# Expert loop of the mixture-of-experts stage handled two row tiles at a time, with shared transposed input, a shared fold bank and one gating multiply per pair

A Trainium2 kernel in raw Bass, reviewed for correctness before it was run.

## The reference

~~~python
import numpy as np
import jax
import jax.numpy as jnp
def _softmax(x, axis=-1):
    return jax.nn.softmax(x, axis=axis)
def _gelu(x):
    return jax.nn.gelu(x, approximate=True)
def _silu(x):
    return jax.nn.silu(x)
def _sigmoid(x):
    return jax.nn.sigmoid(x)
def _layernorm(x, axis=-1, eps=1e-05):
    m = jnp.mean(x, axis=axis, keepdims=True)
    v = jnp.var(x, axis=axis, keepdims=True)
    return (x - m) / jnp.sqrt(v + eps)
def _scatter_add(tgt, idx, src, axis=0):
    return tgt.at[idx].add(src)
def _segment_sum(src, seg, n):
    return jax.ops.segment_sum(src, seg, n)
kernel_name = 'mk_conv_attn_hybrid_d2_conv_nchw256_r4_36733f'
def setup_inputs(seed: int=0):
    np.random.seed(seed)
    _w = jnp.asarray
    def _rec_inputs():
        import jax
        import jax.numpy as jnp
        _gk = jax.random.key(seed)
        x = -0.000125 + 0.9999 * jax.random.normal(jax.random.fold_in(_gk, 1), (32, 64, 16, 16), jnp.float32)
        return x
    x = _rec_inputs()
    def _L0_conv_setup():
        import jax, jax.numpy as jnp
        from jax import lax
        import numpy as np
        K = 3
        PAD = 1
        STRIDE = 1
        key = jax.random.key(seed)
        ks = jax.random.split(key, 6)
        b, c, h, w = (32, 64, 16, 16)
        dim = 64
        x = jax.random.normal(ks[0], (b, c, h, w), dtype=jnp.float32)
        w1 = jax.random.normal(ks[1], (dim * K * K, dim), dtype=jnp.float32) * 0.02
        b1 = jax.random.normal(ks[2], (dim * K * K,), dtype=jnp.float32) * 0.02
        w2 = jax.random.normal(ks[3], (dim * K * K, dim), dtype=jnp.float32) * 0.02
        b2 = jax.random.normal(ks[4], (dim * K * K,), dtype=jnp.float32) * 0.02
        bias = jnp.zeros((dim,), dtype=jnp.float32)
        return {'x': x, 'w1': w1, 'b1': b1, 'w2': w2, 'b2': b2, 'bias': bias}
    _L0_conv_all = _L0_conv_setup()
    _L0_conv_in = {k: v for k, v in _L0_conv_all.items() if k in ('w1', 'b1', 'w2', 'b2', 'bias')}
    del _L0_conv_all
    def _L1_attn_setup():
        import jax, jax.numpy as jnp
        import numpy as np
        N_HASHES = 4
        N_BUCKETS = 8
        NUM_HEADS = 8
        LN_EPS = 1e-05
        def layer_norm(x, g, b):
            m = jnp.mean(x, axis=-1, keepdims=True)
            v = jnp.mean(jnp.square(x - m), axis=-1, keepdims=True)
            return (x - m) * jax.lax.rsqrt(v + LN_EPS) * g + b
        key = jax.random.key(seed)
        ks = jax.random.split(key, 8)
        B, N, C = (16, 2048, 64)
        dff = 4 * C
        w = 0.05
        return {'x': jax.random.normal(ks[0], (B, N, C), jnp.float32), 'rotations': jax.random.normal(ks[1], (1, C, N_HASHES, N_BUCKETS // 2), jnp.float32), 'norm1_g': jnp.ones((C,), jnp.float32), 'norm1_b': jnp.zeros((C,), jnp.float32), 'q_w': jax.random.normal(ks[2], (C, C), jnp.float32) * w, 'kv_w': jax.random.normal(ks[3], (C, 2 * C), jnp.float32) * w, 'norm2_g': jnp.ones((C,), jnp.float32), 'norm2_b': jnp.zeros((C,), jnp.float32), 'fc1_w': jax.random.normal(ks[4], (C, dff), jnp.float32) * w, 'fc1_b': jnp.zeros((dff,), jnp.float32), 'fc2_w': jax.random.normal(ks[5], (dff, C), jnp.float32) * w, 'fc2_b': jnp.zeros((C,), jnp.float32)}
    _L1_attn_all = _L1_attn_setup()
    _L1_attn_in = {k: v for k, v in _L1_attn_all.items() if k in ('rotations', 'norm1_g', 'norm1_b', 'q_w', 'kv_w', 'norm2_g', 'norm2_b', 'fc1_w', 'fc1_b', 'fc2_w', 'fc2_b')}
    del _L1_attn_all
    def _L1_ffn_setup():
        import jax, jax.numpy as jnp
        import numpy as np
        N_EXPERTS = 8
        TOP_K = 2
        key = jax.random.key(seed)
        ks = jax.random.split(key, 5)
        B, T, C, E, H = (8, 512, 64, 8, 682)
        scale = 1.0 / np.sqrt(C)
        return {'x': jax.random.normal(ks[0], (B, T, C), dtype=jnp.float32), 'router_w': jax.random.normal(ks[1], (E, C), dtype=jnp.float32) * scale, 'w1': jax.random.normal(ks[2], (E, H, C), dtype=jnp.float32) * scale, 'w2': jax.random.normal(ks[3], (E, C, H), dtype=jnp.float32) * (1.0 / np.sqrt(H)), 'w3': jax.random.normal(ks[4], (E, H, C), dtype=jnp.float32) * scale}
    _L1_ffn_all = _L1_ffn_setup()
    _L1_ffn_in = {k: v for k, v in _L1_ffn_all.items() if k in ('router_w', 'w1', 'w2', 'w3')}
    del _L1_ffn_all
    return {'x': x, 'L0_conv_w1': _L0_conv_in['w1'], 'L0_conv_b1': _L0_conv_in['b1'], 'L0_conv_w2': _L0_conv_in['w2'], 'L0_conv_b2': _L0_conv_in['b2'], 'L0_conv_bias': _L0_conv_in['bias'], 'L1_attn_rotations': _L1_attn_in['rotations'], 'L1_attn_norm1_g': _L1_attn_in['norm1_g'], 'L1_attn_norm1_b': _L1_attn_in['norm1_b'], 'L1_attn_q_w': _L1_attn_in['q_w'], 'L1_attn_kv_w': _L1_attn_in['kv_w'], 'L1_attn_norm2_g': _L1_attn_in['norm2_g'], 'L1_attn_norm2_b': _L1_attn_in['norm2_b'], 'L1_attn_fc1_w': _L1_attn_in['fc1_w'], 'L1_attn_fc1_b': _L1_attn_in['fc1_b'], 'L1_attn_fc2_w': _L1_attn_in['fc2_w'], 'L1_attn_fc2_b': _L1_attn_in['fc2_b'], 'L1_ffn_router_w': _L1_ffn_in['router_w'], 'L1_ffn_w1': _L1_ffn_in['w1'], 'L1_ffn_w2': _L1_ffn_in['w2'], 'L1_ffn_w3': _L1_ffn_in['w3']}
def reference(x, L0_conv_w1, L0_conv_b1, L0_conv_w2, L0_conv_b2, L0_conv_bias, L1_attn_rotations, L1_attn_norm1_g, L1_attn_norm1_b, L1_attn_q_w, L1_attn_kv_w, L1_attn_norm2_g, L1_attn_norm2_b, L1_attn_fc1_w, L1_attn_fc1_b, L1_attn_fc2_w, L1_attn_fc2_b, L1_ffn_router_w, L1_ffn_w1, L1_ffn_w2, L1_ffn_w3):
    import jax
    import jax.numpy as jnp
    def _L0_conv_ref(x, w1, b1, w2, b2, bias):
        import jax, jax.numpy as jnp
        from jax import lax
        import numpy as np
        K = 3
        PAD = 1
        STRIDE = 1
        b, c, h, w = x.shape
        avg = jnp.mean(x, axis=(2, 3))
        mx = jnp.max(x, axis=(2, 3))
        a = avg @ w1.T + b1
        m = mx @ w2.T + b2
        wt = (m - a).reshape(b * c, 1, K, K)
        wt = jax.nn.softmax(wt, axis=1)
        xr = x.reshape(1, b * c, h, w)
        y = lax.conv_general_dilated(xr, wt, window_strides=(STRIDE, STRIDE), padding=((PAD, PAD), (PAD, PAD)), feature_group_count=b * c, dimension_numbers=('NCHW', 'OIHW', 'NCHW'))
        y = y + jnp.tile(bias, b)[None, :, None, None]
        y = y.reshape(b, c, h, w)
        return y + x
    def _L1_attn_ref(x, rotations, norm1_g, norm1_b, q_w, kv_w, norm2_g, norm2_b, fc1_w, fc1_b, fc2_w, fc2_b):
        import jax, jax.numpy as jnp
        import numpy as np
        N_HASHES = 4
        N_BUCKETS = 8
        NUM_HEADS = 8
        LN_EPS = 1e-05
        def layer_norm(x, g, b):
            m = jnp.mean(x, axis=-1, keepdims=True)
            v = jnp.mean(jnp.square(x - m), axis=-1, keepdims=True)
            return (x - m) * jax.lax.rsqrt(v + LN_EPS) * g + b
        B, N, C = x.shape
        H = NUM_HEADS
        Dh = C // H
        scale = Dh ** (-0.5)
        x_ = layer_norm(x, norm1_g, norm1_b)
        q = (x_ @ q_w).reshape(B, N, H, Dh).transpose(0, 2, 1, 3)
        rotated = jnp.einsum('btf,fhi->bhti', x_, rotations[0])
        rotated = jnp.concatenate([rotated, -rotated], axis=-1)
        buckets = jnp.argmax(rotated, axis=-1)
        one_hot = jax.nn.one_hot(buckets, N_BUCKETS, dtype=x.dtype)
        sum_buckets = jnp.sum(one_hot, axis=2)
        pooled = jnp.einsum('bnf,bhni->bhif', x_, one_hot)
        pooled = pooled / (jax.lax.stop_gradient(sum_buckets)[..., None] + 1e-20)
        rp_x = pooled.reshape(B, N_HASHES * N_BUCKETS, C)
        sumb = jax.lax.stop_gradient(sum_buckets.reshape(B, N_HASHES * N_BUCKETS))
        M = N_HASHES * N_BUCKETS
        kv = (rp_x @ kv_w).reshape(B, M, 2, H, Dh).transpose(2, 0, 3, 1, 4)
        k, v = (kv[0], kv[1])
        attn = jnp.einsum('bhnd,bhmd->bhnm', q, k) * scale
        mask = (sumb >= 1)[:, None, None, :]
        attn = jnp.where(mask, attn, -jnp.finfo(attn.dtype).max)
        attn = jax.nn.softmax(attn, axis=-1)
        out = jnp.einsum('bhnm,bhmd->bnhd', attn, v).reshape(B, N, C)
        x = x + out
        y = layer_norm(x, norm2_g, norm2_b)
        h = jax.nn.gelu(y @ fc1_w + fc1_b, approximate=False)
        y = h @ fc2_w + fc2_b
        return x + y
    def _L1_ffn_ref(x, router_w, w1, w2, w3):
        import jax, jax.numpy as jnp
        import numpy as np
        N_EXPERTS = 8
        TOP_K = 2
        B, T, C = x.shape
        flat = x.reshape(-1, C)
        logits = flat @ router_w.T
        probs = jax.nn.softmax(logits, axis=-1)
        topk_probs, topk_idx = jax.lax.top_k(probs, TOP_K)
        topk_probs = topk_probs / (jnp.sum(topk_probs, axis=-1, keepdims=True) + 1e-09)
        onehot = jax.nn.one_hot(topk_idx, N_EXPERTS, dtype=flat.dtype)
        gates = jnp.einsum('nk,nke->ne', topk_probs, onehot)
        h1 = jnp.einsum('nc,ehc->neh', flat, w1)
        h3 = jnp.einsum('nc,ehc->neh', flat, w3)
        h = jax.nn.silu(h1) * h3
        y = jnp.einsum('neh,ech->nec', h, w2)
        out = jnp.einsum('ne,nec->nc', gates, y)
        return out.reshape(B, T, C)
    def _gn(v, G=32, eps=1e-05):
        B_, C_, H_, W_ = v.shape
        g = v.reshape(B_, G, C_ // G, H_, W_)
        m = jnp.mean(g, axis=(2, 3, 4), keepdims=True)
        s = jnp.var(g, axis=(2, 3, 4), keepdims=True)
        return ((g - m) / jnp.sqrt(s + eps)).reshape(v.shape)
    def _ln_c(v, eps=1e-06):
        m = jnp.mean(v, axis=1, keepdims=True)
        s = jnp.var(v, axis=1, keepdims=True)
        return (v - m) / jnp.sqrt(s + eps)
    def _ln_t(v, eps=1e-05):
        m = jnp.mean(v, axis=-1, keepdims=True)
        s = jnp.var(v, axis=-1, keepdims=True)
        return (v - m) / jnp.sqrt(s + eps)
    def _to_tokens(v):
        B_, C_, H_, W_ = v.shape
        return v.reshape(B_, C_, H_ * W_).transpose(0, 2, 1)
    def _from_tokens(t, like):
        B_, C_, H_, W_ = like.shape
        return t.transpose(0, 2, 1).reshape(B_, C_, H_, W_)
    x = x + _L0_conv_ref(_gn(x), L0_conv_w1, L0_conv_b1, L0_conv_w2, L0_conv_b2, L0_conv_bias)
    t = _to_tokens(x)
    t = t + _L1_attn_ref(_ln_t(t), L1_attn_rotations, L1_attn_norm1_g, L1_attn_norm1_b, L1_attn_q_w, L1_attn_kv_w, L1_attn_norm2_g, L1_attn_norm2_b, L1_attn_fc1_w, L1_attn_fc1_b, L1_attn_fc2_w, L1_attn_fc2_b)
    t = t + _L1_ffn_ref(_ln_t(t), L1_ffn_router_w, L1_ffn_w1, L1_ffn_w2, L1_ffn_w3)
    x = _from_tokens(t, x)
    return x
_drawn_inputs = setup_inputs
def setup_inputs(seed=0):
    import zlib
    import numpy as np
    out = dict(_drawn_inputs(seed))
    spreads = {'L0_conv_bias': (0.0, 0.294),
     'L1_attn_norm1_g': (1.0, 0.6),
     'L1_attn_norm1_b': (0.0, 0.719),
     'L1_attn_norm2_g': (1.0, 0.6),
     'L1_attn_norm2_b': (0.0, 0.8),
     'L1_attn_fc1_b': (0.0, 0.671),
     'L1_attn_fc2_b': (0.0, 0.366)}
    factors = {'L1_attn_rotations': 8.0, 'L1_attn_q_w': 8.0, 'L1_attn_kv_w': 3.658}
    for name, (base, spread) in spreads.items():
        noise = np.random.default_rng([zlib.crc32(name.encode()), seed]).standard_normal(out[name].shape)
        drawn = base * np.exp(spread * noise) if base else spread * noise
        out[name] = jnp.asarray(drawn.astype(out[name].dtype))
    for name, factor in factors.items():
        out[name] = (out[name] * factor).astype(out[name].dtype)
    return out
~~~

## The kernel before

This version passed the check below.

Parts that the change does not touch are left out, as marked.

~~~python
from contextlib import ExitStack
import concourse.bass as bass
from concourse import mybir
from concourse.bass import ds
P = 128
B, C, HH, WW = 32, 64, 16, 16
N = HH * WW
T = B * N
GB = 4
NG = B // GB
GT = GB * N
NJ = GT // P
HASHES, BUCKETS = 4, 8
M = HASHES * BUCKETS
HEADS = 8
DH = C // HEADS
DFF = 4 * C
NE = 8
HID = 682
CH = (HID + P - 1) // P
MT = 256
REG = T + MT
NT = (2 * T + NE * (MT - 1)) // MT
ROW = 2 * C + 2
ROW_SLOTS = 3
DUMP = 2 * T
WROW = 2 * CH * P + CH * C
W2_AT = CH * P
NU = CH // 2
W_SLOTS = 4
X_SLOTS = 8
RES_SLOTS = 4
EPS = 1e-5
MASKED = -1e30
ALU = mybir.AluOpType
ACT = mybir.ActivationFunctionType
F32 = mybir.dt.float32
U32 = mybir.dt.uint32
AX = mybir.AxisListType
CONSTS = dict(ident=P, pair_mean=P, before=P, ones=P, descend=BUCKETS, head_of=HEADS, v_mask=2 * C,
              v_heads=2 * HEADS, region=NE * NJ, scan_keep=NE * (NJ + 1), k_rows=T // MT, tile_no=1, tile_at=1,
              pad=2 * ROW, q_one=1, k_one=1, fold=C)
SMALLS = dict(bias2=1, g1=1, b1=1, g2=1, b2=1, fc1_bias0=2, proj=C + M + 2 * C, fc1=DFF, fc2=2 * C, fc2_bias=C,
              router=NE)
def places_of(table):
    at, n = {}, 0
    for name, wide in table.items():
        at[name] = (n, n + wide)
        n += wide
    return at, n
CONST_AT, NCONST = places_of(CONSTS)
SMALL_AT, NSMALL = places_of(SMALLS)
def hybrid_block(nc, x, consts, smalls, weights, out):
    with ExitStack() as ctx:
        def sb(name, shape, dt=F32):
            return ctx.enter_context(nc.sbuf_tensor(name, shape, dt))
        def ps(name, shape, dt=F32):
            return ctx.enter_context(nc.psum_tensor(name, shape, dt))
        def sem(name):
            return ctx.enter_context(nc.semaphore(name))
        rows = nc.dram_tensor("expert_rows", (NE * REG + MT, ROW), F32).ap()
        results = nc.dram_tensor("expert_results", (DUMP, C), F32).ap()
        const = sb("const", [P, NCONST])
        small = sb("small", [P, NSMALL])
        def const_of(name, p=P):
            return const[0:p, CONST_AT[name][0]:CONST_AT[name][1]]
        def small_of(name, p=P):
            return small[0:p, SMALL_AT[name][0]:SMALL_AT[name][1]]
        ident = const_of("ident")
        pair_mean = const_of("pair_mean")
        before = const_of("before")
# ... lines 72 to 171 left out
        posf = sb("posf", [P, 2, NJ])
        pos = sb("pos", [P, NG, 2, NJ], U32)
        wtok = sb("wtok", [P, NJ, C])
        srow = sb("srow", [P, ROW_SLOTS, 2, NJ, ROW])
        cnt8 = sb("cnt8", [P, NE])
        over = sb("over", [P, NE, T // MT])
        tiles = sb("tiles", [P, NE])
        tiles_end = sb("tiles_end", [P, NE])
        adjust = sb("adjust", [P, NE])
        past = sb("past", [P, NE])
        past_a = sb("past_a", [P, NE])
        n_past = sb("n_past", [P, 1])
        a_past = sb("a_past", [P, 1])
        pad_row = sb("pad_row", [P, NE], U32)
        tile_expert = sb("tile_expert", [P, 1], U32)
        tile_row = sb("tile_row", [P, 1], U32)
        xin = sb("xin", [P, X_SLOTS, 2, ROW])
        wbuf = sb("wbuf", [P, W_SLOTS, CH * P + CH * C])
        xs = sb("xs", [P, 2, MT])
        silu = sb("silu", [P, NU, 512])
        units = sb("units", [P, 2, NU, 512])
        ysb = sb("ysb", [P, 2, MT])
        yout = sb("yout", [P, X_SLOTS, 2, C])
        res = srow[:, :, :, :, :].rearrange("p g k j w -> p (g k j w)")[:, 0:RES_SLOTS * 2 * NJ * C]\
            .rearrange("p (b k j c) -> p b k j c", b=RES_SLOTS, k=2, c=C)
        t3 = sb("t3", [P, 2, NJ, C])
        t4 = hid[:, :, :, :].rearrange("p a b n -> p (a b n)").rearrange("p (i j c) -> p i j c", i=4, c=C)
        bk0 = ps("bk0", [P, 512])
        bk12 = ps("bk12", [P, 2, 512])
        bk34 = ps("bk34", [P, 2, 512])
        bk5 = ps("bk5", [P, 512])
        bk67 = ps("bk67", [P, 2, 512])
        bk6, bk7 = bk67[:, 0, :], bk67[:, 1, :]
        t_ps = bk0[:, :]
        gmean_ps = bk0[:, 0:2]
        gvar_ps = bk0[:, 8:10]
        rot_ps = bk5[:, 0:256]
        pool_ps = bk5[:, 256:256 + C + 1]
        poolt_ps = bk5[0:C + 2, 384:512]
        av_ps = bk5[:, 0:4 * (C + HEADS)].rearrange("p (j c) -> p j c", j=4)
        k_ps = bk34[0:C + 1, 0, 0:P]
        v_ps = bk34[:, 1, 0:256].rearrange("p (b c) -> p b c", b=GB)
        fc1_ps = [bk7, bk6]
        y_ps = bk7.rearrange("p (j c) -> p j c", j=NJ)
        l_ps = bk67[:, :, 0:NJ // 2 * NE].rearrange("p a (q e) -> p a q e", e=NE)
        pos_ps = bk7[:, 64:64 + NE * NJ].rearrange("p (e j) -> p e j", e=NE)
        h1_ps = [bk12[:, 0, :], bk12[:, 1, :], bk34[:, 0, :]]
        h3_ps = [bk34[:, 1, :], bk5[:, :], bk6]
        xt_ps = h1_ps[0][:, 0:MT]
        yt_banks = [bk0, bk7]
        waited = sem("waited")
        consts_loaded = sem("consts_loaded")
        smalls_loaded = sem("smalls_loaded")
        setup_ready = sem("setup_ready")
        proj_ready = sem("proj_ready")
        pe_setup = sem("pe_setup")
        dve_setup = sem("dve_setup")
        x_loaded = [sem(f"x_loaded{b}") for b in range(2)]
        mean_ready = sem("mean_ready")
        gmean_ready = sem("gmean_ready")
        chvar_ready = sem("chvar_ready")
        gvar_done = sem("gvar_done")
        gvar_ready = sem("gvar_ready")
        pool_step = sem("pool_step")
        grstd_ready = sem("grstd_ready")
        xn_ready = sem("xn_ready")
        xres_ready = sem("xres_ready")
        conv_ready = sem("conv_ready")
# ... lines 240 to 325 left out
        def write_pad(queue, row):
            queue.dma_start(rows[ds(row, MT), :].rearrange("(h p) w -> p h w", h=2), pad).then_inc(pads_written, 16)
        @block.sync
        def _(sp):
# ... lines 330 to 344 left out
            def load_weights(t):
                wait(sp, down_done, t - W_SLOTS + 1)
                expert = sp.value_load(tile_expert[t:t + 1, 0:1], min_val=0, max_val=NE - 1)
                sp.dma_start(wbuf[:, t % W_SLOTS, :], weights[ds(expert, 1)].rearrange("e p n -> (e p) n"))\
                    .then_inc(w_loaded[t % W_SLOTS], 16)
            def load_rows(t):
                wait(sp, y_scattered[t % X_SLOTS], 32 * (t // X_SLOTS))
                row = sp.value_load(tile_row[t:t + 1, 0:1], min_val=0, max_val=NE * REG)
                sp.dma_start(xin[:, t % X_SLOTS, :, :], rows[ds(row, MT), :].rearrange("(h p) w -> p h w", h=2))\
                    .then_inc(xin_loaded[t % X_SLOTS], 16)
            sp.wait_ge(sched_ready, 1)
            for t in range(W_SLOTS - 1):
# ... lines 357 to 366 left out
            for b in range(X_SLOTS):
                sp.wait_ge(y_scattered[b], 32 * ((NT - b + X_SLOTS - 1) // X_SLOTS))
            res_v = results.rearrange("(k i p j) c -> i k p (j c)", k=2, i=NG, p=P)
            for i in range(NG):
# ... lines 371 to 374 left out
        def _(pool):
# ... lines 376 to 383 left out
            g.memset(picked[:, :, 0:1], 0.0)
            pool.wait_ge(consts_loaded, 16)
            pool.wait_ge(smalls_loaded, 16)
            for b in range(GB):
                g.tensor_copy(vblk[:, b, :, C:C + HEADS], v_heads)
# ... lines 389 to 393 left out
            def group_rstd(a):
                pool.wait_ge(gvar_ready, 2 * a + 2)
                wait(pool, xn_ready, 2 * a)
                wait(pool, xres_ready, 2 * a)
                g.tensor_tensor(grstd[:, :], gvar[:, :], c_mhalf[:, 0:2], ALU.pow).then_inc(pool_step, 1)
                pool.wait_ge(pool_step, 2 * a + 1)
                g.tensor_scalar(rstd_1[:, :], grstd[:, :], 1.0, None, ALU.add).then_inc(grstd_ready, 1)
                g.tensor_tensor(gshift[:, :], gneg[:, :], grstd[:, :], ALU.mult).then_inc(pool_step, 1)
                pool.wait_ge(pool_step, 2 * a + 2)
                g.tensor_scalar(shift_b[:, :], gshift[:, :], bias2, None, ALU.add).then_inc(grstd_ready, 1)
            def token_rstd(a):
                pool.wait_ge(vare1_ready, 2 * a + 2)
                wait(pool, n1_ready, a)
                wait(pool, u_ready, a)
                g.tensor_tensor(rr[:, :, :].rearrange("p a j -> p (a j)"), vare1[:, :, :].rearrange("p a j -> p (a j)"),
                                c_mhalf[:, :], ALU.pow).then_inc(rr_ready, 1)
            def rstd2(c):
                pool.wait_ge(vare2_ready, c + 1)
                wait(pool, n2_ready, c)
                g.tensor_tensor(r2[:, :], vare2[:, :], c_mhalf[:, 0:NJ], ALU.pow).then_inc(r2_ready, 1)
            def rstd3(d):
                pool.wait_ge(vare3_ready, d + 1)
                wait(pool, wtok_ready, d)
                g.tensor_tensor(r3[:, :], vare3[:, :], c_mhalf[:, 0:NJ], ALU.pow).then_inc(r3_ready, 1)
            def token_sum(a):
                pool.wait_ge(tok_ready, a + 1)
                wait(pool, x2t_ready, a - 1)
                g.tensor_tensor(u_tok[:, a % 2, :, :], tok[:, :, :], fc2_bias.unsqueeze(1).broadcast_to([P, NJ, C]),
                                ALU.add).then_inc(tok_used, 1)
            def unit_sum(a):
                pool.wait_ge(tok_used, a + 1)
                pool.wait_ge(u_ready, a + 1)
                g.tensor_tensor(u_tok[:, a % 2, :, :], u_tok[:, a % 2, :, :], u[:, a % 2, :, :], ALU.add)\
                    .then_inc(ut_ready, 1)
            def residual(c):
                pool.wait_ge(att_read, 2 * c + 2)
                pool.wait_ge(ut_ready, c + 1)
                wait(pool, t2_ready, c)
                g.tensor_tensor(x2t[:, :, :].rearrange("p j c -> p (j c)"),
                                u_tok[:, c % 2, :, :].rearrange("p j c -> p (j c)"),
                                att[:, :, :, :].rearrange("p s j c -> p (s j c)"), ALU.add).then_inc(x2t_ready, 1)
            def row_destinations(d):
                wait(pool, scattered[d % ROW_SLOTS], 2 * NJ * 16 * (d // ROW_SLOTS))
                g.iota(srow[:, d % ROW_SLOTS, :, :, ROW - 1].bitcast(U32), [[T, 2], [1, NJ]], base=d * GT,
                       channel_multiplier=NJ).then_inc(dest_ready, 1)
            def scatter(d, first, n):
                pool.wait_ge(dest_ready, d + 1)
                pool.wait_ge(row_copied, d + 1)
                pool.wait_ge(pos_ready, d + 1)
                pool.sem_inc(waited, 1)
                for m in range(first, first + n):
                    k, j = m % 2, m // 2
                    g.indirect_dma_start(
                        rows[0:NE * REG, :], bass.IndirectOffsetOnAxis(ap=pos[:, d, k, j:j + 1], axis=0),
                        srow[:, d % ROW_SLOTS, k, j, :], None).then_inc(scattered[d % ROW_SLOTS], 16)
            def iteration(a=None, b=None, c=None, d=None, e=None):
                run(a, group_rstd)
                run(c, residual)
                run(c, rstd2)
                run(e, scatter, 5, 11)
                run(a, token_rstd)
                run(d, row_destinations)
                run(d, scatter, 0, 5)
                run(c, rstd3)
                run(a, token_sum)
                run(a, unit_sum)
            pipeline(iteration)
            for t in range(NT):
                pool.wait_ge(yout_ready, t + 1)
                pool.sem_inc(waited, 1)
                for h in range(2):
                    g.indirect_dma_start(
                        results[:, :],
                        bass.IndirectOffsetOnAxis(ap=xin[:, t % X_SLOTS, h, ROW - 1:ROW].bitcast(U32), axis=0),
                        yout[:, t % X_SLOTS, h, :], None, bounds_check=DUMP - 1, oob_is_err=False)\
                        .then_inc(y_scattered[t % X_SLOTS], 16)
        @block.tensor
        def _(pe):
            mm = nc.tensor.matmul
            turn = nc.tensor.transpose
            pe.wait_ge(setup_ready, 1)
            mm(bk12[0:C + 1, 0, 0:C + M + 2 * C], diag_g1[:, :], proj, start=True, stop=True)
            for a in range(2):
                last = mm(bk12[:, 1, a:a + 1], fc1_n[0:C, a * P:(a + 1) * P], b2, start=True, stop=True)
            last.then_inc(pe_setup, 1)
            pe.wait_ge(dve_setup, DVE_SETUP)
            def pair_means(a):
                wait(pe, n1t_ready, 2 * a)
                pe.wait_ge(mean_ready, a + 1)
                mm(gmean_ps, pair_mean, mv[:, :, 0], start=True, stop=True).then_inc(gmean_ready, 1)
            def pair_variances(a):
                pe.wait_ge(chvar_ready, a + 1)
                mm(gvar_ps, pair_mean, chvar[:, :], start=True, stop=True).then_inc(gvar_done, 1)
            def convolution(a, s):
                pe.wait_ge(conv_ready, a + 1)
                pe.wait_ge(xres_ready, 2 * a + 2)
                for f in range(2):
                    o = t_ps[:, (2 * s + f) * P:(2 * s + f + 1) * P]
                    h0 = f * HH // 2
                    mm(o, xres[:, s, h0:h0 + 8, :], ident, start=True, stop=False)
                    for dy in range(3):
                        last = mm(o, hsum[:, s, h0 + dy:h0 + dy + 8, :], ident, start=False, stop=dy == 2)
                if s == 1:
                    last.then_inc(t_ready, 1)
            def turn_n1(a, h):
# ... lines 499 to 502 left out
                for j in range(4):
                    last = turn(bk0[0:C + 1, j * P:(j + 1) * P], n1[:, 4 * h + j, :], ident)
                last.then_inc(n1_turned, 1)
            def rotate(b):
                pe.wait_ge(n1t_ready, 2 * b + 2)
                wait(pe, att_read, 2 * b)
                for j in range(NJ):
                    last = mm(rot_ps[:, j * M:(j + 1) * M], n1t[:, j * P:(j + 1) * P], rot_aug[:, :],
                              start=True, stop=True)
                last.then_inc(rot_ready, 1)
            def queries(b):
                wait(pe, probt_ready, 4 * b)
                for h in range(2):
                    last = mm(bk34[0:C + 1, h, :], q_aug[:, :], n1t[:, h * 512:(h + 1) * 512], start=True, stop=True)
                last.then_inc(q_ready, 1)
            def bucket_sums(b):
# ... lines 519 to 526 left out
            def turn_pooled(b):
                pe.wait_ge(pooled_ready, b + 1)
                turn(poolt_ps, pooled[:, :], ident).then_inc(poolt_ready, 1)
            def keys(b):
                pe.wait_ge(pooledt_ready, b + 1)
                pe.wait_ge(qt_ready, b + 1)
                mm(k_ps, k_aug[:, :], pooled_t[:, :], start=True, stop=True).then_inc(k_ready, 1)
            def values(b):
                pe.wait_ge(rep_ready, b + 1)
# ... lines 536 to 596 left out
            def turn_wtok(c):
                pe.wait_ge(wtok_ready, c + 1)
                pe.wait_ge(hid_ready, 4 * c + 4)
                for q in range(NJ // 2):
                    last = turn(bk6[:, q * P:(q + 1) * P], wtok[:, 2 * q:2 * q + 2, :].rearrange("p a c -> p (a c)"), ident)
                last.then_inc(wt_turned, 1)
            def router(d):
                pe.wait_ge(wt_ready, d + 1)
                pe.wait_ge(t2_ready, d + 1)
                for q in range(NJ // 2):
                    for par in range(2):
                        at = slice(par * C, (par + 1) * C)
                        last = mm(l_ps[:, par, q, :], wtok_t[at, q * P:(q + 1) * P], router_t[at, :],
                                  start=True, stop=True)
                last.then_inc(router_ready, 1)
            def places(d):
                pe.wait_ge(passed_ready, d + 1)
                mm(pos_ps, before, picked[:, :, 1:NJ + 1], start=True, stop=False)
                mm(pos_ps, ones, passed[:, :, 0:NJ], start=False, stop=True).then_inc(pos_counted, 1)
            def iteration(a=None, b=None, c=None, d=None, e=None):
                run(c, attend, 2)
# ... lines 618 to 636 left out
                run(b, scores, 2)
                run(b, turn_prob, 0)
                run(b, scores, 3)
                run(b, turn_prob, 1)
                run(c, fc1, 1)
                run(b, attend, 0)
                run(b, attend, 1)
                run(c, fc2)
                run(b, turn_prob, 2)
                run(b, turn_prob, 3)
                run(a, turn_n1, 0)
            pipeline(iteration)
            pe.wait_ge(sums_kept, NG)
            pe.wait_ge(pos_ready, NG)
            mm(bk7[:, 0:NE], ones, picked[:, :, 0], start=True, stop=True).then_inc(counted, 1)
            pe.wait_ge(sched_ready, 1)
            def turn_rows(t):
                pe.wait_ge(xin_loaded[t % X_SLOTS], 16 * (t // X_SLOTS + 1))
                wait(pe, silu_ready, NU * (t - 1) + 1)
                for h in range(2):
                    last = turn(xt_ps[:, h * P:(h + 1) * P], xin[:, t % X_SLOTS, h, 0:2 * C], ident)
                last.then_inc(xt_turned, 1)
            def up(t, q):
                if q == 0:
                    pe.wait_ge(xs_ready, t + 1)
                    pe.wait_ge(w_loaded[t % W_SLOTS], 16 * (t // W_SLOTS + 1))
                wait(pe, unit_ready, NU * (t - 1) + q + 1)
                for ch in range(2):
                    at = (2 * q + ch) * P
                    for half, bank in ((0, h1_ps[q]), (1, h3_ps[q])):
                        part = slice(half * C, (half + 1) * C)
                        last = mm(bank[:, ch * MT:(ch + 1) * MT], wbuf[part, t % W_SLOTS, at:at + P],
                                  xs[part, t % 2, :], start=True, stop=True)
                        if ch == 1:
                            last.then_inc((h1_ready, h3_ready)[half], 1)
            def down(t):
                wait(pe, yout_ready, t - 1)
                pe.wait_ge(unit_ready, NU * (t + 1))
                for q in range(NU):
                    for ch in range(2):
                        at = W2_AT + (2 * q + ch) * C
                        last = mm(yt_banks[t % 2][ch * C:(ch + 1) * C, 0:MT], wbuf[:, t % W_SLOTS, at:at + C],
                                  units[:, t % 2, q, ch * MT:(ch + 1) * MT], start=q == 0, stop=q == NU - 1)
                last.then_inc(down_done, 1)
            def turn_results(t):
                pe.wait_ge(ysb_ready, t + 1)
                for h in range(2):
                    last = mm(yt_banks[t % 2][:, MT + h * C:MT + (h + 1) * C], ysb[:, t % 2, h * P:(h + 1) * P], fold,
                              start=True, stop=True)
                last.then_inc(y_turned, 1)
            turn_rows(0)
            for t in range(NT):
                for q in range(NU):
                    up(t, q)
                if t + 1 < NT:
                    turn_rows(t + 1)
                if t > 1:
                    turn_results(t - 2)
                if t > 0:
                    down(t - 1)
            turn_results(NT - 2)
            down(NT - 1)
            turn_results(NT - 1)
        @block.scalar
        def _(act):
            f = nc.scalar.activation
            def normalise_x(a):
                act.wait_ge(grstd_ready, 2 * a + 2)
                wait(act, conv_ready, a)
                for s in range(2):
                    f(xpad[:, s, 1:HH + 1, 1:WW + 1], xg[:, a % 2, s, :, :], ACT.Identity, bias=gshift[:, s:s + 1],
                      scale=grstd[:, s:s + 1]).then_inc(xn_ready, 1)
            def add_x(a):
                wait(act, t_ready, a)
                for s in range(2):
                    f(xres[:, s, :, :], xg[:, a % 2, s, :, :], ACT.Identity, bias=shift_b[:, s:s + 1],
                      scale=rstd_1[:, s:s + 1]).then_inc(xres_ready, 1)
            def store_tokens(a):
                act.wait_ge(t_ready, a + 1)
                wait(act, tok_used, a)
                wait(act, cent1_ready, a)
                f(tok[:, :, :], t_ps.rearrange("p (j c) -> p j c", j=NJ), ACT.Copy).then_inc(tok_ready, 1)
            def squares1(a):
                act.wait_ge(cent1_ready, a + 1)
                f(sq1[:, :, :], cent1[:, :, :], ACT.Square).then_inc(sq1_ready, 1)
            def store_n1t(a, h):
                act.wait_ge(n1_turned, 2 * a + h + 1)
                wait(act, rot_ready, a)
                wait(act, q_ready, a)
                f(n1t[:, h * 512:(h + 1) * 512], bk0[0:C + 1, :], ACT.Copy).then_inc(n1t_ready, 1)
            def store_queries(b):
                act.wait_ge(q_ready, b + 1)
                wait(act, s_ready, 4 * b)
                f(qt[:, :], bk34[0:C + 1, :, :].rearrange("c a n -> c (a n)"), ACT.Copy).then_inc(qt_ready, 1)
            def repeat_pooled(b):
                act.wait_ge(pooledt_ready, b + 1)
                for m in range(GB):
                    ins = f(pooled_rep[:, m, :, :],
                            pooled_t[0:C + 1, M * m:M * (m + 1)].unsqueeze(1).broadcast_to([C + 1, 4, M]), ACT.Copy)
                ins.then_inc(rep_ready, 1)
            def key_blocks(b):
# ... lines 738 to 740 left out
                for h in range(HEADS):
                    ins = f(kblk[:, :, h, :], k_of, ACT.Copy, scale=head_of[:, h:h + 1])
                ins.then_inc(kblk_ready, 1)
            def exponentials(b, p):
# ... lines 745 to 749 left out
            def store_prob(b, p):
                act.wait_ge(probt_turned, 4 * b + p + 1)
                wait(act, av_ready, 4 * b + p - 1)
                f(prob_t[:, p % 2, :, :].rearrange("p a n -> p (a n)"), bk34[:, p % 2, :], ACT.Copy)\
                    .then_inc(probt_ready, 1)
            def squares2(b):
                act.wait_ge(cent2_ready, b + 1)
                f(sq2[:, :, :], cent2[:, :, :], ACT.Square).then_inc(sq2_ready, 1)
            def store_n2t(c):
                act.wait_ge(n2_turned, c + 1)
                wait(act, fc1_ready, 4 * c)
                f(n2t[:, :], bk6, ACT.Copy).then_inc(n2t_ready, 1)
            def gelus(c, a):
                for par in range(2):
# ... lines 764 to 769 left out
            def store_wtok(c):
                act.wait_ge(wt_turned, c + 1)
                wait(act, router_ready, c)
                f(wtok_t[:, :], bk6, ACT.Copy).then_inc(wt_ready, 1)
            def copy_rows(c):
                act.wait_ge(wtok_ready, c + 1)
                wait(act, scattered[c % ROW_SLOTS], 2 * NJ * 16 * (c // ROW_SLOTS))
                for k in range(2):
                    ins = f(srow[:, c % ROW_SLOTS, k, :, 0:2 * C].rearrange("p j (a c) -> p j a c", a=2),
                            wtok[:, :, :].unsqueeze(2).broadcast_to([P, NJ, 2, C]), ACT.Copy)
                ins.then_inc(row_copied, 1)
            def router_exp(d):
# ... lines 782 to 795 left out
                run(d, gelus, 0)
                run(c, store_prob, 0)
                run(b, squares1)
                run(c, store_prob, 1)
                run(d, gelus, 1)
                run(c, exponentials, 2)
                run(c, exponentials, 3)
                run(c, store_prob, 2)
                run(c, store_prob, 3)
                run(d, squares3)
                run(b, store_n1t, 0)
                run(b, store_n1t, 1)
                run(c, squares2)
                run(d, store_wtok)
            pipeline(iteration)
            act.wait_ge(pads_ready, 1)
            for e in range(NE // 2, NE):
                write_pad(act, act.value_load(pad_row[0:1, e:e + 1], min_val=0, max_val=NE * REG - MT))
            def store_xs(t):
                act.wait_ge(xt_turned, t + 1)
                wait(act, h3_ready, NU * (t - 1))
                f(xs[:, t % 2, :], xt_ps, ACT.Copy).then_inc(xs_ready, 1)
            def store_results(t):
                act.wait_ge(down_done, t + 1)
                wait(act, y_turned, t - 1)
                f(ysb[:, t % 2, :], yt_banks[t % 2][:, 0:MT], ACT.Copy).then_inc(ysb_ready, 1)
            store_xs(0)
            for t in range(NT):
                for q in range(NU):
                    n = NU * t + q
                    act.wait_ge(h1_ready, n + 1)
                    wait(act, unit_ready, n - NU + 1)
                    f(silu[:, q, :], h1_ps[q], ACT.Silu).then_inc(silu_ready, 1)
                if t + 1 < NT:
                    store_xs(t + 1)
                if t > 0:
                    store_results(t - 1)
            store_results(NT - 1)
            for b in range(X_SLOTS):
                act.wait_ge(y_scattered[b], 32 * ((NT - b + X_SLOTS - 1) // X_SLOTS))
            res_1 = results.rearrange("(k i p j) c -> i k p (j c)", k=2, i=NG, p=P)
            def load_second(i):
                wait(act, t3_sum, i - RES_SLOTS + 1)
                act.dma_start(res[:, i % RES_SLOTS, 1, :, :].rearrange("p j c -> p (j c)"), res_1[i, 1])\
                    .then_inc(res_loaded[i % RES_SLOTS], 16)
            for i in range(RES_SLOTS):
                load_second(i)
            for i in range(NG):
                if i + RES_SLOTS < NG:
                    load_second(i + RES_SLOTS)
                act.wait_ge(t4_ready, i + 1)
                act.dma_start(out[i].rearrange("p j c -> p (j c)"), t4[:, i % 4, :, :].rearrange("p j c -> p (j c)"))\
                    .then_inc(out_stored[i % 4], 16)
            for b in range(4):
                act.wait_ge(out_stored[b], 16 * (NG // 4))
        @block.vector
        def _(dve):
            v = nc.vector
            tt = v.tensor_tensor
            def wide(col, n):
                return col.unsqueeze(2).broadcast_to([col.shape[0], col.shape[1], n])
            dve.wait_ge(consts_loaded, 16)
            dve.wait_ge(smalls_loaded, 16)
# ... lines 859 to 870 left out
            def chained(stage):
                def done(ins):
                    count[stage] += 1
                    ins.then_inc(step_sem[stage], 1)
                    dve.wait_ge(step_sem[stage], count[stage])
                return done
            def channel_statistics(a):
                done = chained("a")
# ... lines 879 to 917 left out
            def normalise1(a):
                dve.wait_ge(rr_ready, a + 1)
                wait(dve, pool_ready, a)
                tt(n1[:, :, 0:C], cent1[:, :, :], wide(rr[:, 1, :], C), ALU.mult).then_inc(n1_ready, 1)
            def normalise0(a):
                dve.wait_ge(rr_ready, a + 1)
                wait(dve, ut_ready, a - 1)
                tt(u[:, a % 2, :, :], cent1[:, :, :], wide(rr[:, 0, :], C), ALU.mult).then_inc(u_ready, 1)
            def buckets(b):
                done = chained("b")
# ... lines 928 to 933 left out
                done(v.tensor_reduce(bfirst[:, :], beq[:, :, :], AX.X, ALU.max))
                tt(onehot[:, :, :], beq[:, :, :], wide(bfirst[:, :], BUCKETS), ALU.is_equal).then_inc(onehot_ready, 1)
            def bucket_means(b):
                done = chained("b")
# ... lines 938 to 954 left out
            def centre_scores(b, p):
# ... lines 956 to 959 left out
                wait(dve, prob_ready, 4 * b + p - 1)
                tt(ssub[:, p % 2, :, :], s_ps, wide(smax[:, p % 2, :], M), ALU.subtract).then_inc(ssub_ready, 1)
            def attended(b, s):
                done = chained("b")
# ... lines 964 to 981 left out
            def normalise2(c):
                dve.wait_ge(r2_ready, c + 1)
                wait(dve, n2_turned, c)
                tt(n2[:, :, :], cent2[:, :, :], wide(r2[:, :], C), ALU.mult).then_inc(n2_ready, 1)
            def centre3(c):
                done = chained("c")
# ... lines 988 to 997 left out
            def normalise3(c):
                dve.wait_ge(r3_ready, c + 1)
                wait(dve, wt_turned, c)
                wait(dve, row_copied, c)
                tt(wtok[:, :, :], cent3[:, :, :], wide(r3[:, :], C), ALU.mult).then_inc(wtok_ready, 1)
            def centre_logits(d):
                done = chained("d")
# ... lines 1005 to 1090 left out
            dve.wait_ge(counted, 1)
            step_done(v.tensor_copy(cnt8[:, :], bk7[:, 0:NE]))
            tt(pad_row[:, :], cnt8[:, :], region[:, :, 0], ALU.add).then_inc(pads_ready, 1)
            nk = T // MT
            step_done(tt(over[:, :, :], wide(cnt8[:, :], nk), k_rows.unsqueeze(1).broadcast_to([P, NE, nk]), ALU.is_gt))
            step_done(v.tensor_reduce(tiles[:, :], over[:, :, :], AX.X, ALU.add))
            v.tensor_scalar(adjust[:, :], tiles[:, :], -float(MT), float(REG), ALU.mult, ALU.add)
            step_done(v.tensor_tensor_scan(tiles_end[:, :], ones[:, 0:NE], tiles[:, :], 0.0, ALU.mult, ALU.add))
            step_done(v.tensor_scalar(past[:, :], tiles_end[:, :], tile_no, None, ALU.is_le))
            step_done(tt(past_a[:, :], past[:, :], adjust[:, :], ALU.mult))
            v.tensor_reduce(n_past[:, :], past[:, :], AX.X, ALU.add)
            step_done(v.tensor_reduce(a_past[:, :], past_a[:, :], AX.X, ALU.add))
            v.tensor_scalar(tile_expert[:, :], n_past[:, :], float(NE - 1), None, ALU.min)
            v.tensor_scalar(tile_row[:, :], a_past[:, :], tile_at, float(NE * REG), ALU.add, ALU.min)\
                .then_inc(sched_ready, 1)
            def gated(t, q):
                n = NU * t + q
                dve.wait_ge(silu_ready, n + 1)
                dve.wait_ge(h3_ready, n + 1)
                if q == 0:
                    wait(dve, down_done, t - 1)
                tt(units[:, t % 2, q, :], h3_ps[q], silu[:, q, :], ALU.mult).then_inc(unit_ready, 1)
            def gate_out(t):
                dve.wait_ge(y_turned, t + 1)
                summed = yt_banks[t % 2][:, MT:MT + 2 * C].rearrange("p (h c) -> p h c", h=2)
                dve.wait_ge(xin_loaded[t % X_SLOTS], 16 * (t // X_SLOTS + 1))
                wait(dve, y_scattered[t % X_SLOTS], 32 * (t // X_SLOTS))
                tt(yout[:, t % X_SLOTS, :, :], summed,
                   wide(xin[:, t % X_SLOTS, :, 2 * C], C), ALU.mult).then_inc(yout_ready, 1)
            for t in range(NT):
                for q in range(NU):
                    gated(t, q)
                if t > 1:
                    gate_out(t - 2)
            gate_out(NT - 2)
            gate_out(NT - 1)
            for i in range(NG):
                dve.wait_ge(res_loaded[i % RES_SLOTS], 32 * (i // RES_SLOTS + 1))
                tt(t3[:, i % 2, :, :], res[:, i % RES_SLOTS, 0, :, :], res[:, i % RES_SLOTS, 1, :, :], ALU.add)\
                    .then_inc(t3_sum, 1)
                dve.wait_ge(t3_sum, i + 1)
                wait(dve, out_stored[i % 4], 16 * (i // 4))
                tt(t4[:, i % 4, :, :], t3[:, i % 2, :, :], t2_all[:, i, :, :], ALU.add).then_inc(t4_ready, 1)
DVE_SETUP = 2
def wait(engine, semaphore, value):
    if value > 0:
        engine.wait_ge(semaphore, value)
def run(group, step, *args):
    if group is not None:
        step(group, *args)
def pipeline(iteration):
    for i in range(NG + 4):
        stages = dict(a=i, b=i - 1, c=i - 2, d=i - 3, e=i - 4)
        iteration(**{k: n for k, n in stages.items() if 0 <= n < NG})
def constants():
    import numpy as np
    p = np.arange(P)[:, None]
    n = np.arange(P)[None, :]
    h = np.arange(HEADS)
    t = {name: np.zeros((P, wide), np.float32) for name, wide in CONSTS.items()}
    t["ident"][:] = p == n
    t["pair_mean"][:] = 0.5 * (p // 2 == n // 2)
    t["before"][:] = p < n
# ... lines 1154 to 1160 left out
    t["scan_keep"][:] = np.tile(np.arange(NJ + 1) > 0, NE)
    t["k_rows"][:] = np.arange(T // MT) * MT
    t["tile_no"][:] = p
    t["tile_at"][:] = p * MT
    pad = np.zeros((P, 2, ROW), np.float32)
    pad[:, :, ROW - 1] = np.full((P, 2), DUMP, np.uint32).view(np.float32)
    t["pad"][:] = pad.reshape(P, -1)
    t["q_one"][C] = 1.0
    t["fold"][:] = p % C == np.arange(C)[None, :]
    t["k_one"][C + 1] = 1.0
    return np.concatenate([t[name] for name in CONSTS], axis=1)
def packed_smalls(inputs):
    import numpy as np
    t = {name: np.zeros((P, wide), np.float32) for name, wide in SMALLS.items()}
    def twice(a):
        return np.concatenate([a, a], axis=0)
    def column(name):
        return np.asarray(inputs[name], np.float32).reshape(-1, 1)
    t["bias2"][:] = twice(column("L0_conv_bias"))
    t["g1"][0:C] = column("L1_attn_norm1_g")
# ... lines 1181 to 1202 left out
def kernel(**inputs):
# ... lines 1204 to 1209 left out
    args = [nc.dram_tensor(name, a.shape, mybir.dt.from_np(a.dtype), kind="ExternalInput").ap()
            for name, a in arrays.items()]
    out = nc.dram_tensor("out_0", (NG, P, NJ, C), F32, kind="ExternalOutput").ap()
# ... lines 1213 to 1217 left out
~~~

## The change

The expert loop takes its 71 row tiles in pairs, so that fixed instruction costs on ScalarE and VectorE are paid once per pair. Both tiles' transposed rows fill one PSUM bank and are copied to `xs` by a single activation. Both tiles' folded results go into one bank, `fold_ps`, which reuses `h3_ps[0]`, and one `tensor_tensor` multiplies them by the gates into two neighbouring `yout` slots. The down projections keep `bk0` and `bk7` to themselves.

~~~diff
--- before.py
+++ after.py
@@ -20,8 +20,9 @@
 CH = (HID + P - 1) // P
 MT = 256
 REG = T + MT
 NT = (2 * T + NE * (MT - 1)) // MT
+NPAIR = (NT + 1) // 2
 ROW = 2 * C + 2
 ROW_SLOTS = 3
 DUMP = 2 * T
 WROW = 2 * CH * P + CH * C
@@ -186,9 +187,9 @@
         tile_expert = sb("tile_expert", [P, 1], U32)
         tile_row = sb("tile_row", [P, 1], U32)
         xin = sb("xin", [P, X_SLOTS, 2, ROW])
         wbuf = sb("wbuf", [P, W_SLOTS, CH * P + CH * C])
-        xs = sb("xs", [P, 2, MT])
+        xs = sb("xs", [P, 2 * MT])
         silu = sb("silu", [P, NU, 512])
         units = sb("units", [P, 2, NU, 512])
         ysb = sb("ysb", [P, 2, MT])
         yout = sb("yout", [P, X_SLOTS, 2, C])
@@ -216,10 +217,11 @@
         l_ps = bk67[:, :, 0:NJ // 2 * NE].rearrange("p a (q e) -> p a q e", e=NE)
         pos_ps = bk7[:, 64:64 + NE * NJ].rearrange("p (e j) -> p e j", e=NE)
         h1_ps = [bk12[:, 0, :], bk12[:, 1, :], bk34[:, 0, :]]
         h3_ps = [bk34[:, 1, :], bk5[:, :], bk6]
-        xt_ps = h1_ps[0][:, 0:MT]
-        yt_banks = [bk0, bk7]
+        xt_ps = h1_ps[0]
+        fold_ps = h3_ps[0]
+        y_banks = [bk0, bk7]
         waited = sem("waited")
         consts_loaded = sem("consts_loaded")
         smalls_loaded = sem("smalls_loaded")
         setup_ready = sem("setup_ready")
@@ -458,9 +460,9 @@
                 run(a, token_sum)
                 run(a, unit_sum)
             pipeline(iteration)
             for t in range(NT):
-                pool.wait_ge(yout_ready, t + 1)
+                pool.wait_ge(yout_ready, t // 2 + 1)
                 pool.sem_inc(waited, 1)
                 for h in range(2):
                     g.indirect_dma_start(
                         results[:, :],
@@ -651,53 +653,58 @@
             mm(bk7[:, 0:NE], ones, picked[:, :, 0], start=True, stop=True).then_inc(counted, 1)
             pe.wait_ge(sched_ready, 1)
             def turn_rows(t):
                 pe.wait_ge(xin_loaded[t % X_SLOTS], 16 * (t // X_SLOTS + 1))
-                wait(pe, silu_ready, NU * (t - 1) + 1)
+                wait(pe, silu_ready, NU * (t - 1 - t % 2) + 1)
                 for h in range(2):
-                    last = turn(xt_ps[:, h * P:(h + 1) * P], xin[:, t % X_SLOTS, h, 0:2 * C], ident)
+                    last = turn(xt_ps[:, (2 * (t % 2) + h) * P:(2 * (t % 2) + h + 1) * P], xin[:, t % X_SLOTS, h, 0:2 * C], ident)
                 last.then_inc(xt_turned, 1)
             def up(t, q):
                 if q == 0:
-                    pe.wait_ge(xs_ready, t + 1)
+                    pe.wait_ge(xs_ready, t // 2 + 1)
                     pe.wait_ge(w_loaded[t % W_SLOTS], 16 * (t // W_SLOTS + 1))
+                    wait(pe, yout_ready, t // 2 - 1)
                 wait(pe, unit_ready, NU * (t - 1) + q + 1)
                 for ch in range(2):
                     at = (2 * q + ch) * P
                     for half, bank in ((0, h1_ps[q]), (1, h3_ps[q])):
                         part = slice(half * C, (half + 1) * C)
                         last = mm(bank[:, ch * MT:(ch + 1) * MT], wbuf[part, t % W_SLOTS, at:at + P],
-                                  xs[part, t % 2, :], start=True, stop=True)
+                                  xs[part, t % 2 * MT:(t % 2 + 1) * MT], start=True, stop=True)
                         if ch == 1:
                             last.then_inc((h1_ready, h3_ready)[half], 1)
             def down(t):
-                wait(pe, yout_ready, t - 1)
+                wait(pe, ysb_ready, t - 1)
                 pe.wait_ge(unit_ready, NU * (t + 1))
                 for q in range(NU):
                     for ch in range(2):
                         at = W2_AT + (2 * q + ch) * C
-                        last = mm(yt_banks[t % 2][ch * C:(ch + 1) * C, 0:MT], wbuf[:, t % W_SLOTS, at:at + C],
+                        last = mm(y_banks[t % 2][ch * C:(ch + 1) * C, 0:MT], wbuf[:, t % W_SLOTS, at:at + C],
                                   units[:, t % 2, q, ch * MT:(ch + 1) * MT], start=q == 0, stop=q == NU - 1)
                 last.then_inc(down_done, 1)
-            def turn_results(t):
+            def fold_results(t):
                 pe.wait_ge(ysb_ready, t + 1)
+                wait(pe, unit_ready, NU * min(2 * (t // 2) + 3, NT - 1) + 1)
                 for h in range(2):
-                    last = mm(yt_banks[t % 2][:, MT + h * C:MT + (h + 1) * C], ysb[:, t % 2, h * P:(h + 1) * P], fold,
-                              start=True, stop=True)
+                    at = (2 * (t % 2) + h) * C
+                    last = mm(fold_ps[:, at:at + C], ysb[:, t % 2, h * P:(h + 1) * P], fold, start=True, stop=True)
                 last.then_inc(y_turned, 1)
-            turn_rows(0)
-            for t in range(NT):
-                for q in range(NU):
-                    up(t, q)
-                if t + 1 < NT:
-                    turn_rows(t + 1)
-                if t > 1:
-                    turn_results(t - 2)
-                if t > 0:
-                    down(t - 1)
-            turn_results(NT - 2)
-            down(NT - 1)
-            turn_results(NT - 1)
+            for t in range(2):
+                turn_rows(t)
+            for i in range(NPAIR):
+                for t in pair(i):
+                    for q in range(NU):
+                        up(t, q)
+                if i + 1 < NPAIR:
+                    for t in pair(i + 1):
+                        turn_rows(t)
+                if i > 0:
+                    for t in pair(i - 1):
+                        fold_results(t)
+                for t in pair(i):
+                    down(t)
+            for t in pair(NPAIR - 1):
+                fold_results(t)
         @block.scalar
         def _(act):
             f = nc.scalar.activation
             def normalise_x(a):
@@ -810,28 +817,29 @@
             pipeline(iteration)
             act.wait_ge(pads_ready, 1)
             for e in range(NE // 2, NE):
                 write_pad(act, act.value_load(pad_row[0:1, e:e + 1], min_val=0, max_val=NE * REG - MT))
-            def store_xs(t):
-                act.wait_ge(xt_turned, t + 1)
-                wait(act, h3_ready, NU * (t - 1))
-                f(xs[:, t % 2, :], xt_ps, ACT.Copy).then_inc(xs_ready, 1)
+            def store_xs(i):
+                n = len(pair(i))
+                act.wait_ge(xt_turned, 2 * i + n)
+                wait(act, h3_ready, NU * 2 * i)
+                f(xs[:, 0:n * MT], xt_ps[:, 0:n * MT], ACT.Copy).then_inc(xs_ready, 1)
             def store_results(t):
                 act.wait_ge(down_done, t + 1)
                 wait(act, y_turned, t - 1)
-                f(ysb[:, t % 2, :], yt_banks[t % 2][:, 0:MT], ACT.Copy).then_inc(ysb_ready, 1)
+                f(ysb[:, t % 2, :], y_banks[t % 2][:, 0:MT], ACT.Copy).then_inc(ysb_ready, 1)
             store_xs(0)
-            for t in range(NT):
-                for q in range(NU):
-                    n = NU * t + q
-                    act.wait_ge(h1_ready, n + 1)
-                    wait(act, unit_ready, n - NU + 1)
-                    f(silu[:, q, :], h1_ps[q], ACT.Silu).then_inc(silu_ready, 1)
-                if t + 1 < NT:
-                    store_xs(t + 1)
-                if t > 0:
-                    store_results(t - 1)
-            store_results(NT - 1)
+            for i in range(NPAIR):
+                for t in pair(i):
+                    for q in range(NU):
+                        n = NU * t + q
+                        act.wait_ge(h1_ready, n + 1)
+                        wait(act, unit_ready, n - NU + 1)
+                        f(silu[:, q, :], h1_ps[q], ACT.Silu).then_inc(silu_ready, 1)
+                if i + 1 < NPAIR:
+                    store_xs(i + 1)
+                for t in pair(i):
+                    store_results(t)
             for b in range(X_SLOTS):
                 act.wait_ge(y_scattered[b], 32 * ((NT - b + X_SLOTS - 1) // X_SLOTS))
             res_1 = results.rearrange("(k i p j) c -> i k p (j c)", k=2, i=NG, p=P)
             def load_second(i):
@@ -1109,30 +1117,34 @@
                 dve.wait_ge(h3_ready, n + 1)
                 if q == 0:
                     wait(dve, down_done, t - 1)
                 tt(units[:, t % 2, q, :], h3_ps[q], silu[:, q, :], ALU.mult).then_inc(unit_ready, 1)
-            def gate_out(t):
-                dve.wait_ge(y_turned, t + 1)
-                summed = yt_banks[t % 2][:, MT:MT + 2 * C].rearrange("p (h c) -> p h c", h=2)
-                dve.wait_ge(xin_loaded[t % X_SLOTS], 16 * (t // X_SLOTS + 1))
-                wait(dve, y_scattered[t % X_SLOTS], 32 * (t // X_SLOTS))
-                tt(yout[:, t % X_SLOTS, :, :], summed,
-                   wide(xin[:, t % X_SLOTS, :, 2 * C], C), ALU.mult).then_inc(yout_ready, 1)
-            for t in range(NT):
-                for q in range(NU):
-                    gated(t, q)
-                if t > 1:
-                    gate_out(t - 2)
-            gate_out(NT - 2)
-            gate_out(NT - 1)
+            def gate_out(i):
+                n = len(pair(i))
+                dve.wait_ge(y_turned, 2 * i + n)
+                for t in pair(i):
+                    dve.wait_ge(xin_loaded[t % X_SLOTS], 16 * (t // X_SLOTS + 1))
+                    wait(dve, y_scattered[t % X_SLOTS], 32 * (t // X_SLOTS))
+                at = 2 * i % X_SLOTS
+                tt(yout[:, at:at + n, :, :], fold_ps[:, 0:2 * n * C].rearrange("p (t h c) -> p t h c", t=n, h=2),
+                   xin[:, at:at + n, :, 2 * C].unsqueeze(3).broadcast_to([P, n, 2, C]), ALU.mult).then_inc(yout_ready, 1)
+            for i in range(NPAIR):
+                for t in pair(i):
+                    for q in range(NU):
+                        gated(t, q)
+                if i > 0:
+                    gate_out(i - 1)
+            gate_out(NPAIR - 1)
             for i in range(NG):
                 dve.wait_ge(res_loaded[i % RES_SLOTS], 32 * (i // RES_SLOTS + 1))
                 tt(t3[:, i % 2, :, :], res[:, i % RES_SLOTS, 0, :, :], res[:, i % RES_SLOTS, 1, :, :], ALU.add)\
                     .then_inc(t3_sum, 1)
                 dve.wait_ge(t3_sum, i + 1)
                 wait(dve, out_stored[i % 4], 16 * (i // 4))
                 tt(t4[:, i % 4, :, :], t3[:, i % 2, :, :], t2_all[:, i, :, :], ALU.add).then_inc(t4_ready, 1)
 DVE_SETUP = 2
+def pair(i):
+    return range(2 * i, min(2 * i + 2, NT))
 def wait(engine, semaphore, value):
     if value > 0:
         engine.wait_ge(semaphore, value)
 def run(group, step, *args):
~~~

## The check

The check is the build for the chip, then a run in the instruction-level simulator with its race detector on. The run must end, and the outputs must be finite and agree with the reference within bounds. The ways it can end:

A. it passes
B. a data race: two accesses to the same memory (SBUF, PSUM or DRAM) that nothing orders, a PSUM bank conflict among them
C. a semaphore race: a wait that different increments can meet, or an increment or clear that is not ordered with a wait and can change what the wait sees
D. deadlock or hang: instructions wait on each other for ever, whether the build finds the cycle, the simulator stops, or the run times out
E. NaN or inf turns up in an output or on the way
F. wrong values: finite, but they differ from the reference by more than the check allows
G. a read of memory that was never written or still holds another tile's data, or an access out of bounds
H. the build refuses the kernel: no space, an operand or instruction that the hardware rules do not allow, or a check of the builder such as low-precision accumulation
I. the chip stops the program with an error

## The review, before the run

Numbers: `NT = (16384 + 2040) // 256 = 71`, `NPAIR = 36`, `NU = 3`, and `pair(35)` holds only tile 70.

**`xt_ps` (all of `bk12[:, 0]`).** PE `turn_rows` writes it and ACT `store_xs` reads it. For t = 2i+2 and 2i+3, `NU * (t - 1 - t % 2) + 1` is 3(2i+1)+1, so silu(2i+1, 0) has left the bank. `up` of the next pair waits for `xs_ready >= t // 2 + 1`. Safe.

**`xs`, now single-buffered.** `store_xs(i)` waits for `h3_ready >= 6i`, which covers every `up` of the earlier pairs. Each trip issues h3 after h1, so the h1 reads are covered too. Safe.

**`y_banks`.** `down(t)` waits for `ysb_ready >= t - 1`, so `store_results(t - 2)` has read the bank. Safe.

**`ysb`.** `store_results(t)` waits for `y_turned >= t - 1`, so fold(t-2) has finished. Safe.

**`units`.** `gated(t, 0)` waits for `down_done >= t - 1`. Safe.

**`yout`, `xin`.** `at = 2 * i % X_SLOTS` is even, so a pair never wraps. Both slots' `y_scattered` counts are awaited. The Pool waits for `t // 2 + 1`, at most 36, and there are 36 `gate_out` calls. Shapes are `[P, n, 2, C]` on all three operands. Safe.

**`fold_ps` = `h3_ps[0]`, inside the loop.** Three accesses must be ordered.
- fold(pair i-1) after gated(2i+1, 0): `NU * min(2 * (t // 2) + 3, NT - 1) + 1` gives 3(2i+1)+1. Good; at i = 35 it clamps to tile 70.
- `gate_out(i-1)` after both folds: `y_turned >= 2(i-1) + n`. Good.
- The next write of the bank after `gate_out`: the only guard is in `up`, `wait(pe, yout_ready, t // 2 - 1)`. At pair i it requires `gate_out(i-2)`, the last pair folded. Good while another `up` follows.

**`fold_ps`, the tail.** This place deserves the least trust. The last PE steps are:
1. `up(70, 0..2)`, which waits for `yout_ready >= 34`, so `gate_out(33)` is done.
2. fold(68) and fold(69) into `fold_ps[:, 0:256]`.
3. `down(70)`.
4. fold(70) into `fold_ps[:, 0:128]`.

No `up` stands between steps 2 and 4. fold(70) waits for `ysb_ready >= 71` and `unit_ready >= 211`, and `down(70)` before it waits for `unit_ready >= 213`.

VectorE's last trip runs gated(70, 0..2) and then `gate_out(34)`, which reads `fold_ps[:, 0:256]`. `unit_ready` reaches 213 before that read begins.

The other path is through ACT. `store_results(70)` waits for `down_done >= 71` and `y_turned >= 69`, neither of which comes from `gate_out(34)`. No PE wait on this path requires `yout_ready >= 35`.

So the read of tile 68's columns and the write of tile 70's are unordered. They also share a bank and all quadrants, which the Trainium skill's page "PSUM — Partial Sum Buffer" says must be guarded by semaphore. In practice `down(70)` and the ACT copy probably give the read enough time, so values may come out right, but a detector that follows semaphores should report it. The old code had this edge: `down(t)` waited for `yout_ready >= t - 1` ahead of `turn_results(t)`.

**Deadlock.** PE, ACT and DVE orders agree: fold(pair i-1) needs `ysb` from ACT trip i-1, and `store_results(2i)` needs fold(2i-2), which PE issues before `down(2i)`. The interleaving of `load_rows` and `load_weights` on SP is not shown. PE now turns rows 2i+3 before `down(2i)`, so rows must be loaded at least about three tiles ahead. With eight slots that is likely. A lead of a full eight, with rows ahead of weights in each trip, would block. A small risk remains.

**Numerics, uninitialised reads, build.** The arithmetic is unchanged, the half pair reads only columns it wrote, `start=True` on each fold overwrites, and SBUF use is unchanged.

Chances: A 9%, B 78%, C 2%, D 7%, E 0.5%, F 1.5%, G 0.5%, H 1%, I 0.5%.

Forecast: B

## The result

The version failed with a data race.

~~~text
PsumBankConflict: PSUM bank conflict (core 0): PE WRITE(bk34) and the earlier DVE READ(bk34) both use PSUM bank 4, partitions 0-31, and nothing orders them: the earlier instruction is DVE instruction #900 and engine PE is only synchronized with DVE instructions through #899. Two engines may not access one 2048-byte PSUM bank within the same 32-partition quadrant at the same time, reads included and whether or not their bytes overlap (here partitions 0-127 on DVE and 0-127 on PE): the bank is one single-ported RAM per partition and the hardware does not arbitrate. On trn2 the NEFF runs to completion and NRT reports TRAINIUM_NC_ERROR_TYPE_PSUM_COLLISION (NRT_EXEC_COMPLETED_WITH_ERR, code 1004), a colliding read can return corrupted data and a colliding Activation or DVE write is mostly dropped; measured for every pairing of a PE write, an Activation read or write and a DVE read or write in one block, clean across quadrants and across banks. Order the two with a semaphore wait, or put them on different banks. (neuron-cc's scheduler fences such pairs, in a pass concourse does not run; Tile serializes the accesses to each PSUM bank.)
Prior Instruction I-11426 : DVE TensorTensor wait:S[y_scattered5]>=256 out=[dt.float32@yout_set+512:[[1024, 128], [1, 256]]] in=[dt.float32@bk34_set+512:[[1024, 128], [1, 256]], dt.float32@xin_set+1168:[[2080, 128], [130, 4], [0, 64]]] op=AluOpType.mult  update:S[yout_ready]++1
Current Instruction I-7396 :  PE Matmult wait:S[unit_ready]>=211 out=[dt.float32@bk34_set+512:[[1024, 128], [1, 64]]] in=[dt.float32@const_set+1104:[[1168, 128], [1, 64]], dt.float32@ysb_set:[[512, 128], [1, 128]]] start_tensor_calc=True stop_tensor_calc=True tile_size=(128, 128) tile_position=(0, 0) 
~~~

## The repair

A later version passed the same check. Against the failing version:

~~~diff
--- before.py
+++ after.py
@@ -677,18 +677,19 @@
                 pe.wait_ge(unit_ready, NU * (t + 1))
                 for q in range(NU):
                     for ch in range(2):
                         at = W2_AT + (2 * q + ch) * C
                         last = mm(y_banks[t % 2][ch * C:(ch + 1) * C, 0:MT], wbuf[:, t % W_SLOTS, at:at + C],
                                   units[:, t % 2, q, ch * MT:(ch + 1) * MT], start=q == 0, stop=q == NU - 1)
                 last.then_inc(down_done, 1)
             def fold_results(t):
                 pe.wait_ge(ysb_ready, t + 1)
+                wait(pe, yout_ready, t // 2)
                 wait(pe, unit_ready, NU * min(2 * (t // 2) + 3, NT - 1) + 1)
                 for h in range(2):
                     at = (2 * (t % 2) + h) * C
                     last = mm(fold_ps[:, at:at + C], ysb[:, t % 2, h * P:(h + 1) * P], fold, start=True, stop=True)
                 last.then_inc(y_turned, 1)
             for t in range(2):
                 turn_rows(t)
             for i in range(NPAIR):
                 for t in pair(i):
~~~

## Why

**The fault.** The folds of the last pair have no wait that covers VectorE's read of the pair before, though both use `fold_ps = h3_ps[0]`, which is `bk34[:, 1, :]`.

Inside the loop, the only wait that orders `gate_out` before the next write of that bank is in `up`: `wait(pe, yout_ready, t // 2 - 1)`. `fold_results` waits only for `ysb_ready` and `unit_ready`. Folding pair j in trip j+1 is safe because `up(2j+2, 0)` comes first and waits for `yout_ready >= j`, so `gate_out(0)` to `gate_out(j-1)` are finished.

Pair 35 holds only tile 70 (`NT = 71`, `NPAIR = 36`). It is folded after the loop, where no further `up` runs. The last `up` with `q == 0` is `up(70, 0)`, and it waits for `35 - 1 = 34`, which covers `gate_out(33)` only.

**The two instructions in the message.**
- The DVE read waits on `S[y_scattered5]>=256`. From `32 * (t // X_SLOTS)` and `t % X_SLOTS` this gives t = 69, so it is `gate_out(34)`. The offsets agree: `at = 68 % 8 = 4`, and `yout_set+512` is slot 4 at 128 elements a slot. It reads 256 columns, tiles 68 and 69.
- The PE write waits on `S[unit_ready]>=211`, a value that tiles 68, 69 and 70 share because of the `min`. It reads `ysb_set` at offset 0, so the tile is even and h is 0. `gate_out(34)` waits for `y_turned >= 70`, so the folds of 68 and 69 finish before it. That leaves `fold_results(70)`.

**Order of events.** On PE, folds 68 and 69 come first, then `down(70)`, then `fold_results(70)`. On DVE, gated(70, 0..2) comes first, then `gate_out(34)`. `down(70)` waits for `unit_ready >= 213`, the last gated multiply, which comes just before `gate_out(34)` in DVE's code. This fits the message's "only synchronized with DVE instructions through #899", with the read as #900.

The route through ScalarE adds nothing. `store_results(70)` waits for `down_done >= 71` and `y_turned >= 69`, and PE itself raises both. The write to columns 0:64 and the read of columns 0:256 therefore have no order. Their bytes overlap, so this is more than a shared bank.

**The repair.** The one added line is `wait(pe, yout_ready, t // 2)` in `fold_results`. For t = 70 it asks for 35, which is reached when `gate_out(34)` completes. For every earlier pair j it asks for j, which `up` has already waited for, so it changes nothing there.

This is a cure. `yout_ready` is raised by the reading instruction itself, so PE cannot write until the read is done.

It cannot close a cycle. `gate_out(34)` needs folds 68 and 69, which PE issues earlier, the row loads of tiles 68 and 69, which PE's `turn_rows` has already waited for, the gated multiplies of tile 70, which `down(70)` has already waited for, and the scatters of tiles 60 and 61, which need `yout_ready >= 31`. The repaired version passed, so the rest of the pair scheme needed no change to pass.

**Not settled.** The run does not show whether read and write overlapped in time in the simulator, nor whether the outputs would have been right without the detector.

## On a chip

Harm is possible on a chip: if `gate_out(34)` is late, PE can collide with its read of the bank or overwrite tile 68's columns with tile 70's results. The Trainium skill's page "PSUM — Partial Sum Buffer" says the hardware does not arbitrate such a pair, raises an error and can return wrong data to the reader, and the tool message says the same. How often the two would really overlap after `down(70)` and the ScalarE copy is not run.

## The review in hindsight

The review was right, in place and in letter. The deciding step was to ask of the tail what it had just proved for the loop: "The next write of the bank after `gate_out`: the only guard is in `up`", and then "No `up` stands between steps 2 and 4." It closed the ways around with numbers: `unit_ready >= 213` stops just short of the read, and `store_results(70)` does not depend on `gate_out(34)`. It named the missing condition, `yout_ready >= 35`, which is the value the repair's wait takes at t = 70.

Its remark that values may come out right remains open. Its remaining deadlock doubt, over lines left out above, did not come true: the version with the one added wait ran to the end. No real flaw in the argument.

## What to carry to other kernels

When a wait that protects a shared PSUM bank sits in one user of the bank, check every other writer of it, above all in the epilogue where the guarding step no longer runs. Look for a covering wait in each function that writes the bank, not in one of them alone (here both `up` and `fold_results` write it), and check its count at every place the call is made. For the last trip, write down the exact count each wait asks for and which instruction raises the semaphore to it: here 34 was waited for and 35 was needed. Give the last group its own trace, full or half-filled: by the code, an even tile count would have left the same gap here.
